# A change to a kernel

A Trainium2 kernel in raw Bass. Each change is traced through the code before it is run; then its result is given, and at the end why.

## The inputs

The reference program's inputs, by name, type and shape:

~~~text
x: float32 [8, 256, 144]
cond_1152: float32 [8, 144]
L0_cond_W_qkv: float32 [144, 432]
L0_cond_b_qkv: float32 [432]
L0_cond_W_proj: float32 [144, 144]
L0_cond_b_proj: float32 [144]
L0_cond_W_fc1: float32 [144, 576]
L0_cond_b_fc1: float32 [576]
L0_cond_W_fc2: float32 [576, 144]
L0_cond_b_fc2: float32 [144]
L0_cond_W_ada: float32 [144, 864]
L0_cond_b_ada: float32 [864]
L1_cond_P: float32 [144, 64]
L1_cond_W: float32 [2016, 144]
L1_cond_b: float32 [2016]
~~~

## The kernel

This version passes the check below. Parts that the changes do not touch are left out, as marked.

~~~python
from contextlib import ExitStack
import concourse.bass as bass
from concourse import mybir
F32 = mybir.dt.float32
BF16 = mybir.dt.bfloat16
ACT = mybir.ActivationFunctionType
ALU = mybir.AluOpType
AX = mybir.AxisListType
def cond_seq_program(nc, x, cond, w_qkv, b_qkv, w_proj, b_proj, w_fc1, b_fc1, w_fc2, b_fc2,
                     w_ada, b_ada, p_mat, w_rot, b_rot, out):
    B, L, C = x.shape
    H = 16
    D = C // H
    FF = w_fc1.shape[1]
    R = p_mat.shape[1]
    NV = w_rot.shape[0]
    LT = L // 128
    NT = B * LT
    CB = C - 128
    QC = 96
# ... lines 21 to 26 stand in the diff
    SQUARINGS = 14
    VR = 16
    VP = NV // VR
# ... lines 30 to 32 left out
    with ctx:
        def sb(name, shape, dt=F32):
            return ctx.enter_context(nc.sbuf_tensor(name, shape, dt))
# ... lines 36 to 41 left out
        ident = sb("ident", [128, 128])
        identb = sb("identb", [128, 128], BF16)
        half_i = sb("half_i", [R, B, R])
        ones_row = sb("ones_row", [1, 128])
# ... lines 46 to 52 stand in the diff
        wfc1_b = sb("wfc1_b", [CB + 1, FF])
        wfc2 = sb("wfc2", [97, FC, C])
        wada_a = sb("wada_a", [128, 6 * C])
        wada_b = sb("wada_b", [CB + 1, 6 * C])
        pa = sb("pa", [128, R])
        pbm = sb("pbm", [CB, R])
# ... lines 59 to 65 stand in the diff
        crec = sb("crec", [B, C])
        silu = sb("silu", [B, C + 1])
# ... lines 68 to 71 left out
        ms = sb("ms", [128, 2, 2 * C])
        vsb = wr[0:B, :, :].rearrange("b r k -> b (r k)")[:, 0:NV]
        up = sb("up", [R, B, R])
        aa = sb("aa", [R, B, 2, R])
# ... lines 76 to 81 stand in the diff
        gm = sb("gm", [R, 2 * R + 1])
        ew = sb("ew", [R, R])
        rp = sb("rp", [1, 1])
        linv = sb("linv", [R, R])
        linvT = sb("linvT", [R, R])
        pT = sb("pT", [R, C])
        qtu = sb("qtu", [R, C])
        qsq = sb("qsq", [R, C])
        qn = sb("qn", [R, 8])
# ... lines 91 to 100 stand in the diff
        mv = sb("mv", [128, NT, 2])
# ... lines 102 to 105 left out
        lnu = sb("lnu", [128, NT])
# ... lines 107 to 115 stand in the diff
        qs = sb("qs", [128, 2, H, L], BF16)
        ks = sb("ks", [128, 2, H, L], BF16)
        ve = sb("ve", [128, 2, LT, H, 32])
# ... lines 119 to 123 left out
        rden = sb("rden", [128, LT, H])
        otok = sb("otok", [128, LT, C + 1])
        oTa = sb("oTa", [128, L])
# ... lines 127 to 137 stand in the diff
        m7 = pb("m7", [128, 512])
        misc = {6: m6, 7: m7}
        S = {}
        def s(name):
            if name not in S:
                S[name] = sem(name)
            return S[name]
        A_STAGES = {"P": -1, "X": 0, "M": 1, "F": 2, "N": 3}
        A_USES = {6: [("qk01", "F"), ("tt0", "P"), ("qk2", "F"), ("oc", "P"), ("hT", "N"), ("nmT", "M")],
                  7: [("tt1", "P"), ("v", "M"), ("proj", "P"), ("oT0", "X"), ("oT1", "X"), ("oT2", "X"), ("oT3", "X")]}
        A_FIRST, A_LAST = -3, B
        B_STAGES = {"R": -1, "D": 0, "U": 1, "N": 2}
        B_USES = {6: [("x2T", "R"), ("hT", "N"), ("w", "R")], 7: [("fc2", "D"), ("z", "R")]}
        B_FIRST, B_LAST = -2, B
# ... lines 152 to 164 left out
            def filled(self, ins, name):
                ins.then_inc(s(f"bank{self.where[name][0]}_filled"), 1)
# ... lines 167 to 174 left out
            def drained(self, ins, name):
                ins.then_inc(s(f"bank{self.where[name][0]}_drained"), 1)
            def await_drain(self, eng, name, b):
                bank, k = self.at(name, b)
                eng.wait_ge(s(f"bank{bank}_drained"), k + 1)
        def settled(eng, name):
            eng.sem_inc(s(f"{name}_passed"), 1)
        UA = Shared(A_STAGES, A_USES, A_FIRST, {6: 0, 7: 0})
        UB = Shared(B_STAGES, B_USES, B_FIRST, {bank: (A_LAST - A_FIRST + 1) * len(names) for bank, names in A_USES.items()})
        def real(b):
            return not isinstance(b, int) or 0 <= b < B
        def later(b):
            return not isinstance(b, int) or b > 0
        def run(eng, first, last, lo, hi, turn):
            for t in range(first, lo):
                turn(t, t % 2)
            with eng.Fori(0, (hi - lo) // 2) as i:
                for u in range(2):
                    turn(i * 2 + (lo + u), (lo + u) % 2)
            for t in range(hi, last + 1):
                turn(t, t % 2)
        A_TURNS = (A_FIRST, A_LAST, 1, 5)
# ... lines 197 to 199 left out
        def _(sp):
# ... lines 201 to 216 left out
            sp.dma_start(wp_b[0:CB, :], w_proj[128:C, :]).then_inc(s("wp_loaded"), 16)
            sp.dma_start(wp_b[CB:CB + 1, :], b_proj.rearrange("(a n) -> a n", a=1)).then_inc(s("wp_loaded"), 16)
            sp.dma_start(wfc1_a[:, :], w_fc1[0:128, :]).then_inc(s("mlp_loaded"), 16)
            sp.dma_start(wfc1_b[0:CB, :], w_fc1[128:C, :]).then_inc(s("mlp_loaded"), 16)
# ... lines 221 to 226 stand in the diff
            for i, at in enumerate((2, 5)):
                sp.dma_start(gates[:, i, :, :], scr_ada[:, at * C:at * C + C].partition_broadcast(128)).then_inc(s("gates_loaded"), 16)
            sp.wait_ge(s("v_ready"), 4)
            sp.wait_ge(s("up_zeroed"), 1)
            at = 0
            for i in range(R - 1):
                n = R - 1 - i
                sp.dma_start(up[i:i + 1, :, i + 1:R], vsb[:, at:at + n], allow_slow_non_contiguous=(n == 1)).then_inc(s("up_loaded"), 16)
                at += n
            def modulation(b, slot, at, n):
                if later(n):
# ... lines 238 to 244 stand in the diff
            def turn_a(t, par):
                if real(t + 3):
                    modulation(t + 3, (par + 1) % 2, 0, t + 3)
                if real(t + 2):
                    b = t + 2
                    UA.await_drain(sp, "qk2", b)
                    settled(sp, "sp")
                    if later(b):
                        sp.wait_ge(s("stacks_loaded"), b * 96)
                        settled(sp, "sp")
                    sp.dma_start(scr_qk[0].rearrange("(c p) n -> p c n", p=QC), parts[:, 0, :, :]).then_inc(s("parts_written"), 16)
                    for i, name in enumerate(("mid_ready", "low_ready")):
                        sp.wait_ge(s(name), b + 1)
                        settled(sp, "sp")
                        sp.dma_start(scr_qk[i + 1].rearrange("(c p) n -> p c n", p=QC), parts[:, i + 1, :, :]).then_inc(s("parts_written"), 16)
                    sp.wait_ge(s("parts_written"), b * 48 + 48)
                    settled(sp, "sp")
                    if real(t):
                        sp.wait_ge(s("exp_done"), t * 8 + 10)
                        settled(sp, "sp")
                    qkv = scr_qk.rearrange("t (k d h) n -> t k d (h n)", k=2, d=D)
                    for stack, which, runs in ((qs, 0, Q_RUNS), (ks, 1, K_RUNS)):
                        row = 0
                        for part, n, repeat in runs:
                            src = qkv[part:part + n, which]
                            if repeat > 1:
                                src = src.to_broadcast([repeat, D, H * L])
                            rows = D * n * repeat
                            sp.dma_start(stack[row:row + rows, par, :, :].rearrange("p h l -> p (h l)"), src).then_inc(s("stacks_loaded"), 16)
                            row += rows
                if real(t + 1):
                    b = t + 1
                    UA.await_drain(sp, "nmT", b)
                    settled(sp, "sp")
                    sp.dma_start(qs[KS:KS + 2, (par + 1) % 2, :, :].rearrange("t h l -> t (h l)"), nmT[:, :]).then_inc(s("shift_loaded"), 16)
# ... lines 280 to 292 left out
        def _(pool):
            def zero_then_select(t, view, pattern, base, fill, name):
                nc.gpsimd.memset(t, 0.0).then_inc(s(name), 1)
                pool.wait_ge(s(name), 1)
                nc.gpsimd.affine_select(out=view, in_=view, compare_op=ALU.not_equal, fill=fill, base=base,
                                        pattern=pattern, channel_multiplier=1).then_inc(s(name), 1)
# ... lines 299 to 302 left out
            zero_then_select(gm[:, :], gm[:, R + 1:2 * R + 1], [[-1, R]], 0, 1.0, "gm_ready")
# ... lines 304 to 313 stand in the diff
            pool.wait_ge(s("stacks_zeroed"), 2)
# ... lines 315 to 317 left out
            pool.wait_ge(s("ve_zeroed"), 1)
# ... lines 319 to 361 stand in the diff
            act.sem_inc(s("exp_done"), 2)
# ... lines 363 to 365 left out
            nc.scalar.copy(siluT_a[:, :], ps[0][:, 0:B]).then_inc(s("siluT_ready"), 1)
# ... lines 367 to 372 left out
            for i in range(4):
                act.wait_ge(s("v_filled"), i + 1)
# ... lines 375 to 380 stand in the diff
                m = u.await_fill(act, "hT", b)
                if u is UA and (not isinstance(b, int) or b >= 2):
                    UA.await_drain(act, "v", b - 2)
# ... lines 384 to 390 stand in the diff
                    m = UA.await_fill(act, "qk01", b)
                    if later(b):
                        act.wait_ge(s("rest_ready"), b)
                        act.wait_ge(s("parts_written"), b * 48)
                    both = m[0:QC, :].rearrange("p (c l) -> p c l", c=2)
                    nc.scalar.copy(qk32[:, 0:2, :], both)
                    UA.drained(nc.scalar.copy(parts[:, 0, 0:2, :], both), "qk01")
                    m = UA.await_fill(act, "qk2", b)
                    nc.scalar.copy(qk32[:, 2, :], m[0:QC, 0:L])
                    UA.drained(nc.scalar.copy(parts[:, 0, 2, :], m[0:QC, 0:L]), "qk2")
                if real(t - 1):
                    m = UA.await_fill(act, "oc", t - 1)
                    nc.scalar.copy(oTa[:, :], m[:, 0:L])
                    UA.drained(nc.scalar.copy(oTb[:, :], m[0:CB + 1, L:2 * L]), "oc")
                def exps(g):
                    for mt in range(LT):
                        n = 2 * g + mt
                        act.wait_ge(s("scores_filled"), t * 8 + n + 1)
                        if mt == 0 and g >= 2:
                            UA.await_drain(act, f"oT{g - 2}", t)
                        nc.scalar.activation(pex[:, n % 4, :, :], pst[n % 2][:, :, :], ACT.Exp,
                                             scale=ATT_SCALE).then_inc(s("exp_done"), 1)
                def evac_oT(g):
                    m = UA.await_fill(act, f"oT{g}", t)
                    if g == 0 and later(t):
                        UA.await_drain(act, "tt1", t - 1)
                    UA.drained(nc.scalar.copy(oT[:, g, :], m[:, 0:L]), f"oT{g}")
                if real(t):
                    exps(0)
                    exps(1)
                    evac_oT(0)
                    exps(2)
                if real(t + 3):
                    evac_hT(UA, t + 3, (par + 1) % 2)
                if real(t):
                    evac_oT(1)
                    exps(3)
                    evac_oT(2)
                    evac_oT(3)
# ... lines 430 to 452 left out
        def _(dve):
            steps = [0]
            def then(ins, name="dve_step"):
                steps[0] += 1
                ins.then_inc(s("dve_step"), 1)
# ... lines 458 to 467 stand in the diff
            nc.vector.tensor_tensor(silu[:, 0:C], csb[:, :], crec[:, :], ALU.mult).then_inc(s("silu_ready"), 1)
# ... lines 469 to 478 left out
            def statistics(n):
# ... lines 480 to 489 left out
                then(nc.vector.tensor_tensor(lnu[:, :], lnt[:, :], lnv[:, :], ALU.mult))
                then(nc.vector.tensor_scalar(lnt[:, :], lnu[:, :], -0.5, 1.5, ALU.mult, ALU.add))
# ... lines 492 to 510 stand in the diff
            then(nc.vector.tensor_copy(qtu[:, :], pst[0][0:R, 0, 0:C]))
            then(nc.vector.tensor_tensor(qsq[:, :], qtu[:, :], qtu[:, :], ALU.mult))
            nc.vector.tensor_reduce(qn[:, 0:1], qsq[:, :], AX.X, ALU.add).then_inc(s("qn_ready"), 1)
# ... lines 514 to 518 left out
            then(nc.vector.tensor_tensor(qn[:, 6:7], qn[:, 5:6], qn[:, 2:3], ALU.mult))
            nc.vector.tensor_scalar(qt[:, :], qtu[:, :], qn[:, 6:7], None, ALU.mult).then_inc(s("qt_ready"), 1)
# ... lines 521 to 546 stand in the diff
            for i in range(2):
                nc.vector.tensor_scalar(aa[:, :, i, :], q0[:, :, :], (-1.0) ** i * 2.0 ** -SQUARINGS, None, ALU.mult).then_inc(s("aa_ready"), 1)
# ... lines 549 to 565 left out
            with dve.Fori(0, SQUARINGS) as j:
                for i in range(2):
                    dve.wait_ge(s("sq_filled"), j * 2 + i + 1)
                    e = ef[:, hB * i:hB * i + hB, :, :].rearrange("p b e n -> p (b e n)")
# ... lines 570 to 581 stand in the diff
                for t in range(LT):
                    i = b * LT + t
                    ins = nc.vector.tensor_scalar(hb[:, t, :], xin[:, bass.ds(i, 1), :].rearrange("p a c -> p (a c)"),
# ... lines 585 to 590 left out
            def turn_a(t, par):
# ... lines 592 to 599 left out
                def maxima(us):
                    for u in us:
                        k, lt = u // 2, u % 2
# ... lines 603 to 608 stand in the diff
                    if real(t - 1):
                        UA.await_drain(dve, "oT3", t - 1)
                    slot = (par + 1) % 2
                    UA.drained(nc.vector.tensor_copy(ve[:, slot, :, :, 0:D], m[:, 0:LT * C].rearrange("p (t h d) -> p t h d", t=LT, d=D)), "v")
                    maxima(range(4, 6))
                if real(t - 1):
# ... lines 615 to 627 stand in the diff
                    dve.wait_ge(s("max_done"), b * 16 + 18)
                    nc.vector.tensor_copy(nmb[:, :, 0, :], nm[:, :, :]).then_inc(s("shift_high"), 1)
                    dve.wait_ge(s("shift_high"), b + 1)
                    nc.vector.tensor_tensor(nmb[:, :, 1, :], nm[:, :, :], nmb[:, :, 0, :], ALU.subtract).then_inc(s("shift_ready"), 1)
                    m = UA.await_fill(dve, "nmT", b)
# ... lines 633 to 647 stand in the diff
                        dve.wait_ge(s("x2_ready"), t)
                    UB.drained(gated(m, t, 1), "fc2")
                if real(t - 1):
# ... lines 651 to 655 left out
                    slot = (par + 1) % 2
# ... lines 657 to 662 left out
        def _(pe):
# ... lines 664 to 690 left out
            for i in range(4):
                if i >= 2:
                    pe.wait_ge(s("v_ready"), i - 1)
                cols = slice(504 * i, 504 * i + 504)
# ... lines 695 to 697 left out
                mm(o, ones_row[0:1, 0:B], br[0:1, cols], start=False, stop=True).then_inc(s("v_filled"), 1)
            pe.wait_ge(s("p_loaded"), 32)
            tr(pst[1][0:R, 0, 0:128], pa[:, :], ident[:, :])
# ... lines 701 to 725 stand in the diff
            last.then_inc(s("upT_filled"), 1)
            pe.wait_ge(s("aa_ready"), 2)
            for b in range(B):
                last = mm(pst[1][0:R, b // 4, R * (b % 4):R * (b % 4) + R], aa[:, b, 1, :], aa[:, b, 0, :], start=True, stop=True)
# ... lines 730 to 734 left out
            for b in range(B):
                for e in range(2):
                    last = mm(ef_out(b, e), a2[:, b, :], qq[:, b, e, :], start=True, stop=True)
            last.then_inc(s("e0_filled"), 1)
            with pe.Fori(0, SQUARINGS) as j:
                for i in range(2):
                    pe.wait_ge(s("ef_step"), j * 2 + i + 1)
                    settled(pe, "pe")
                    for b in range(4 * i, 4 * i + 4):
# ... lines 744 to 758 stand in the diff
                    k = src.shape[2] - 128
                    last = tr(m[0:k, L + 128 * lt:L + 128 * lt + 128], src[:, lt, 128:128 + k], ident[:, :])
                return last
            def project(o, a, b, wa, wb):
# ... lines 763 to 771 stand in the diff
            pe.wait_ge(s("identb_ready"), 1)
            pe.wait_ge(s("wp_loaded"), 48)
            def turn_a(t, par):
# ... lines 775 to 779 left out
                def qk(name, chunks):
                    def make(b):
                        UA.await_drain(pe, "hT", b)
# ... lines 783 to 790 stand in the diff
                    def make(b):
                        UA.await_drain(pe, "oT3", b)
                        m = UA.claim(pe, f"tt{lt}", b)
                        for g in range(G):
                            last = tr(m[:, 128 * g:128 * g + 128], oT[:, g, 128 * lt:128 * lt + 128], ident[:, :])
                        UA.filled(last, f"tt{lt}")
                    use(f"tt{lt}", t - 1, make)
                def max_scores(us):
# ... lines 799 to 803 left out
                    for u in us:
                        k, lt = u // 2, u % 2
                        pe.wait_ge(s("max_done"), (t + 1) * 16 + u + 1)
                        for i in range(2):
                            hd = 2 * k + i
                            last = mm(ps[u % 2][:, L * i:L * i + L], qs[0:KS, slot, hd, 128 * lt:128 * lt + 128],
                                      ks[0:KS, slot, hd, :], start=True, stop=True)
                        last.then_inc(s("max_filled"), 1)
                def values(b):
                    slot = (par + 1) % 2
# ... lines 814 to 821 stand in the diff
                    m = UA.claim(pe, "oc", b)
                    UA.filled(two_chunks(m, otok), "oc")
                def projection(b):
                    UA.await_drain(pe, "oc", b)
                    m = UA.claim(pe, "proj", b)
                    for lt in range(LT):
                        rows = slice(128 * lt, 128 * lt + 128)
                        last = project(m[:, C * lt:C * lt + C], oTa[:, rows], oTb[:, rows], wp_a[:, :], wp_b[:, :])
# ... lines 830 to 884 left out
            run(pe, *A_TURNS, turn_a)
# ... lines 886 to 891 stand in the diff
                        make(b)
                    else:
                        UB.skip(pe, name, b)
                def up_projection():
                    b, slot = t + 1, (par + 1) % 2
                    if not real(b):
                        return
                    UB.await_drain(pe, "hT", b)
                    if not isinstance(b, int) or b >= 2:
                        pe.wait_ge(s("gelu_done"), b - 1)
# ... lines 902 to 908 stand in the diff
                    m = UB.claim(pe, "x2T", b)
                    UB.filled(two_chunks(m, x2c[:, (par + 1) % 2, :, :]), "x2T")
                def down_projection(b):
                    pe.wait_ge(s("gelu_done"), b + 1)
                    m = UB.claim(pe, "fc2", b)
                    for lt in range(LT):
                        for c in range(FC):
                            k = 97 if c == FC - 1 else 96
                            last = mm(m[:, C * lt:C * lt + C], gT[0:k, par, c, 128 * lt:128 * lt + 128], wfc2[0:k, c, :],
# ... lines 918 to 958 left out
~~~

## The check

Each version is built for the chip and then run in the instruction-level simulator with its race detector on. The run must end, and the outputs must be finite and agree with the reference within bounds. A version can fail by a data race, a semaphore race, a deadlock, NaN or inf, wrong values, a read of memory that it has not written, or a refusal by the build. The simulator fills memory that was never written with NaN and refuses most reads of bytes that still belong to an earlier tile.

## Change 1, to the kernel above

~~~diff
--- before.py
+++ after.py
@@ -21,6 +21,7 @@
     NQ = 2 * C // QC
     FC = FF // 96
     G = H // 4
+    SR = 6 * CB + 3
     KS = 96
     ATT_SCALE = float(D) ** -0.5
     ATT_EPS = 1e-6
@@ -46,7 +47,10 @@
         wqkv_a = sb("wqkv_a", [128, 3 * C])
         wqkv_b = sb("wqkv_b", [CB + 1, 3 * C])
         wqk_a = sb("wqk_a", [128, 2 * C])
-        wqk_b = sb("wqk_b", [CB + 1, 2 * C])
+        wqkv_r = sb("wqkv_r", [SR, 3 * C], BF16)
+        wfc1_r = sb("wfc1_r", [SR, FF], BF16)
+        wqk_r = sb("wqk_r", [SR, 2 * C], BF16)
+        wpart = sb("wpart", [CB + 1, 3, 3 * C + FF], BF16)
         wp_a = sb("wp_a", [128, C])
         wp_b = sb("wp_b", [CB + 1, C])
         wfc1_a = sb("wfc1_a", [128, FF])
@@ -59,7 +63,8 @@
         wr = sb("wr", [VP, VR, C])
         br = sb("br", [1, NV])
         wrT_a = sb("wrT_a", [128, NV])
-        wrT_b = sb("wrT_b", [CB, NV])
+        late = sb("late", [128, NV])
+        wrT_b = late[0:CB, :]
         csb = sb("csb", [B, C])
         cexp = sb("cexp", [B, C])
         cden = sb("cden", [B, C])
@@ -76,6 +81,7 @@
         a2 = sb("a2", [R, B, R])
         q0 = sb("q0", [R, B, R])
         qq = sb("qq", [R, B, 2, R])
+        wrest = qq[0:CB + 1, :, :, :].rearrange("p b t r -> p (b t r)")[:, 0:3 * C + FF]
         ef = sb("ef", [R, B, 2, R])
         efs = sb("efs", [R, B, R])
         fq = sb("fq", [R, B, C])
@@ -91,10 +97,15 @@
         qt = sb("qt", [R, C])
         qa = sb("qa", [128, R])
         qb = sb("qb", [CB, R])
-        sm = sb("sm", [R, 2, R + 1])
-        ew2 = sb("ew2", [R, 2, R])
-        sg = sb("sg", [1, R])
-        st1 = sb("st1", [1, 4])
+        q1 = sb("q1", [R, R])
+        q1m = sb("q1m", [R, R])
+        q1r = sb("q1r", [R, R])
+        q1u = sb("q1u", [R, R])
+        pm = sb("pm", [R, R])
+        sgn = sb("sgn", [R, 8])
+        srow = sb("srow", [R, R])
+        sdia = sb("sdia", [R, R])
+        scol = sb("scol", [R, 1])
         ss = sb("ss", [R, R])
         xin = sb("xin", [128, NT, C])
         bst = sb("bst", [128, NT, 6])
@@ -107,9 +118,11 @@
         rstd = sb("rstd", [128, NT])
         hb = sb("hb", [128, LT, C])
         hs = sb("hs", [128, LT, C])
-        h = sb("h", [128, LT, C + 1])
+        h = sb("h", [128, LT, C])
+        hr = sb("hr", [128, LT, SR], BF16)
+        hrest = sb("hrest", [128, LT, 2, CB])
         hTa = sb("hTa", [128, 2, L])
-        hTb = sb("hTb", [CB + 1, 2, L])
+        hTr = sb("hTr", [SR, 2, L], BF16)
         qk32 = sb("qk32", [QC, NQ, L])
         qkr = sb("qkr", [QC, NQ, L])
         parts = sb("parts", [QC, 3, NQ, L], BF16)
@@ -127,11 +140,11 @@
         oTb = sb("oTb", [CB + 1, L])
         res = sb("res", [128, LT, C])
         gT = pex[0:97, :, :, :].rearrange("p a b l -> p (a b) l")[:, 0:12, :].rearrange("p (s c) l -> p s c l", s=2)
-        x2Ta = sb("x2Ta", [128, L])
-        x2Tb = sb("x2Tb", [CB, L])
-        zT = sb("zT", [R, L])
-        x2c = sb("x2c", [128, 2, LT, C])
-        osb = sb("osb", [128, 2, LT, C])
+        x2Ta = late[:, 0:L]
+        x2Tb = late[0:CB, L:2 * L]
+        zT = late[0:R, 2 * L:3 * L]
+        x2c, osb = (late[:, at:at + 2 * LT * C].rearrange("p (s t c) -> p s t c", s=2, t=LT)
+                    for at in (3 * L, 3 * L + 2 * LT * C))
         ps = [pb(f"ps{i}", [128, 512]) for i in range(2)]
         pst = [pb(f"pst{i}", [128, 4, L]) for i in range(2)]
         m6 = pb("m6", [128, 512])
@@ -221,6 +234,11 @@
             sp.dma_start(wfc1_b[CB:CB + 1, :], b_fc1.rearrange("(a n) -> a n", a=1)).then_inc(s("mlp_loaded"), 16)
             sp.dma_start(wfc2[0:96, :, :], w_fc2.rearrange("(c p) n -> p c n", p=96)).then_inc(s("mlp_loaded"), 16)
             sp.dma_start(wfc2[96:97, FC - 1, :], b_fc2.rearrange("(a n) -> a n", a=1)).then_inc(s("mlp_loaded"), 16)
+            sp.wait_ge(s("wpart_ready"), 3)
+            for dst, at, n in ((wqkv_r, 0, 3 * C), (wfc1_r, 3 * C, FF)):
+                for i, part in enumerate((0, 1, 2, 0, 1, 0)):
+                    sp.dma_start(dst[CB * i:CB * i + CB, :], wpart[0:CB, part, at:at + n]).then_inc(s("wstack_loaded"), 16)
+                sp.dma_start(dst[6 * CB:SR, :], wpart[CB:CB + 1, :, at:at + n]).then_inc(s("wstack_loaded"), 16)
             sp.wait_ge(s("ada_ready"), 2)
             sp.dma_start(scr_ada, ada[:, :]).then_inc(s("ada_written"), 16)
             sp.wait_ge(s("ada_written"), 16)
@@ -238,7 +256,7 @@
                     sp.wait_ge(s("ms_loaded"), n * 16)
                     settled(sp, "sp")
                 if not isinstance(n, int) or n >= 2:
-                    sp.wait_ge(s("h_ready"), n - 1)
+                    sp.wait_ge(s("h_step"), n * 5 - 5)
                 settled(sp, "sp")
                 sp.dma_start(ms[:, slot, :], scr_ada[bass.ds(b, 1), at:at + 2 * C].rearrange("a n -> (a n)").partition_broadcast(128)
                              ).then_inc(s("ms_loaded"), 16)
@@ -304,10 +322,9 @@
             zero_then_select(ew[:, :], ew[:, :], [[-1, R]], -1, 1.0, "ew_ready")
             pool.wait_ge(s("ew_ready"), 2)
             nc.gpsimd.memset(ew[0:1, R - 1:R], 1.0).then_inc(s("ew_ready"), 1)
-            zero_then_select(ew2[:, :, :], ew2[:, :, :], [[0, 2], [-1, R]], -1, 1.0, "ew2_ready")
-            nc.gpsimd.memset(sm[:, :, :], 0.0).then_inc(s("sm_zeroed"), 1)
+            nc.gpsimd.memset(sgn[:, :], -1.0).then_inc(s("exponent_set"), 1)
             zero_then_select(half_i[:, :, :], half_i[:, :, :], [[0, B], [-1, R]], 0, 0.5, "half_ready")
-            nc.gpsimd.memset(h[:, :, C:C + 1], 1.0).then_inc(s("h_one"), 1)
+            nc.gpsimd.memset(hr[:, :, 6 * CB:SR], 1.0).then_inc(s("h_one"), 1)
             nc.gpsimd.memset(otok[:, :, C:C + 1], 1.0).then_inc(s("h_one"), 1)
             nc.gpsimd.memset(qs[:, :, :, :], 0.0).then_inc(s("stacks_zeroed"), 1)
             nc.gpsimd.memset(ks[0:KS, :, :, :], 0.0).then_inc(s("stacks_zeroed"), 1)
@@ -319,43 +336,35 @@
             nc.gpsimd.memset(ve[:, :, :, :, D:D + 1], 1.0).then_inc(s("ve_zeroed"), 1)
             pool.wait_ge(s("ident_ready"), 2)
             nc.gpsimd.tensor_copy(identb[:, :], ident[:, :]).then_inc(s("identb_ready"), 1)
-            pool.sem_inc(s("x1_ready"), 1)
+            pool.wait_ge(s("exponent_set"), 1)
+            pool.wait_ge(s("q_ready"), 2)
+            with pool.Fori(0, R) as j:
+                def step(ins, k):
+                    ins.then_inc(s("sign_step"), 1)
+                    pool.wait_ge(s("sign_step"), j * 11 + k)
+                    if k in (1, 3):
+                        settled(pool, "sign_step")
+                col = bass.ds(j, 1)
+                step(nc.gpsimd.tensor_tensor(q1m[:, :], q1[:, :], ident[0:R, col].to_broadcast([R, R]), ALU.mult), 1)
+                step(nc.gpsimd.partition_all_reduce(q1r[:, :], q1m[:, :], R, bass.bass_isa.ReduceOp.add), 2)
+                step(nc.gpsimd.tensor_copy(sgn[:, 1:2], q1r[:, col]), 3)
+                step(nc.gpsimd.tensor_scalar(sgn[:, 2:3], sgn[:, 1:2], 0.0, 0.5, ALU.is_ge, ALU.subtract), 4)
+                nc.gpsimd.tensor_tensor(pm[:, col], q1r[:, col], sgn[:, 2:3], ALU.add).then_inc(s("pivot_kept"), 1)
+                step(nc.gpsimd.tensor_tensor(sgn[:, 3:4], sgn[:, 1:2], sgn[:, 2:3], ALU.add), 5)
+                step(nc.gpsimd.tensor_tensor(sgn[:, 4:5], sgn[:, 3:4], sgn[:, 3:4], ALU.mult), 6)
+                step(nc.gpsimd.tensor_tensor(sgn[:, 5:6], sgn[:, 4:5], sgn[:, 0:1], ALU.pow), 7)
+                step(nc.gpsimd.tensor_tensor(sgn[:, 6:7], sgn[:, 5:6], sgn[:, 3:4], ALU.mult), 8)
+                step(nc.gpsimd.tensor_tensor(sgn[:, 7:8], q1[:, col], sgn[:, 6:7], ALU.mult), 9)
+                step(nc.gpsimd.tensor_tensor(q1u[:, :], q1r[:, :], sgn[:, 7:8].to_broadcast([R, R]), ALU.mult), 10)
+                step(nc.gpsimd.tensor_tensor(q1[:, :], q1[:, :], q1u[:, :], ALU.subtract), 11)
             def wide(v):
                 return v.unsqueeze(1).to_broadcast([128, LT, C])
-            def modulate(n, slot, u, b):
-                pool.wait_ge(s("normed"), n + 1)
-                pool.wait_ge(s("ms_loaded"), n * 16 + 16)
-                if later(n):
-                    pool.wait_ge(s("h_ready"), n)
-                nc.gpsimd.tensor_tensor(hs[:, :, :], hb[:, :, :], wide(ms[:, slot, C:2 * C]), ALU.mult).then_inc(s("scaled"), 1)
-                pool.wait_ge(s("scaled"), n + 1)
-                if later(b):
-                    u.await_drain(pool, "hT", b - 1)
-                nc.gpsimd.tensor_tensor(h[:, :, 0:C], hs[:, :, :], wide(ms[:, slot, 0:C]), ALU.add).then_inc(s("h_ready"), 1)
-            def turn_a(t, par):
-                if real(t + 2):
-                    b = t + 2
-                    UA.await_drain(pool, "qk2", b)
-                    nc.gpsimd.tensor_tensor(qkr[:, :, :], qk32[:, :, :], parts[:, 0, :, :], ALU.subtract).then_inc(s("rest_ready"), 1)
-                    pool.wait_ge(s("mid_ready"), b + 1)
-                    if later(b):
-                        pool.wait_ge(s("parts_written"), b * 48)
-                    nc.gpsimd.tensor_tensor(parts[:, 2, :, :], qkr[:, :, :], parts[:, 1, :, :], ALU.subtract).then_inc(s("low_ready"), 1)
-                if real(t + 3):
-                    modulate(t + 3, (par + 1) % 2, UA, t + 3)
-                if real(t - 1):
-                    UA.await_drain(pool, "proj", t - 1)
-                    xb = xin[:, bass.ds((t - 1) * LT, LT), :]
-                    nc.gpsimd.tensor_tensor(xb, xb, res[:, :, :], ALU.add).then_inc(s("x1_ready"), 1)
             def turn_b(t, par):
                 if real(t):
                     UB.await_drain(pool, "fc2", t)
                     if not isinstance(t, int) or t >= 2:
                         pool.wait_ge(s("out_ready"), t - 1)
                     nc.gpsimd.tensor_tensor(x2c[:, par, :, :], xin[:, bass.ds(t * LT, LT), :], res[:, :, :], ALU.add).then_inc(s("x2_ready"), 1)
-                if real(t + 2):
-                    modulate(t + 2 + B, par, UB, t + 2)
-            run(pool, *A_TURNS, turn_a)
             run(pool, *B_TURNS, turn_b)
         @block.scalar
         def _(act):
@@ -375,6 +384,12 @@
                 nc.scalar.copy(vsb[:, 504 * i:504 * i + 504], misc[6 + i % 2][0:B, 0:504]).then_inc(s("v_ready"), 1)
             act.wait_ge(s("lnv_ready"), 1)
             nc.scalar.activation(lns[:, :], lnv[:, :], ACT.Sqrt).then_inc(s("lns_ready"), 1)
+            act.wait_ge(s("gm_ready"), 2)
+            act.sem_inc(s("inv_step"), 1)
+            with act.Fori(0, R // 8) as i:
+                for u in range(8):
+                    act.wait_ge(s("elim_filled"), i * 16 + 2 * u + 2)
+                    nc.scalar.copy(gm[:, R + 1:2 * R + 1], pst[1][0:R, 0, 0:R]).then_inc(s("inv_step"), 1)
             act.wait_ge(s("qn_ready"), 1)
             nc.scalar.activation(qn[:, 1:2], qn[:, 0:1], ACT.Sqrt).then_inc(s("qn_root"), 1)
             def evac_hT(u, b, slot):
@@ -384,7 +399,7 @@
                 if u is UB and (not isinstance(b, int) or b >= 2):
                     act.wait_ge(s("fc1_filled"), b - 1)
                 nc.scalar.copy(hTa[:, slot, :], m[:, 0:L])
-                u.drained(nc.scalar.copy(hTb[:, slot, :], m[0:CB + 1, L:2 * L]), "hT")
+                u.drained(nc.scalar.copy(hTr[:, slot, :], m[0:SR, L:L + L // 2].bitcast(BF16)), "hT")
             def turn_a(t, par):
                 if real(t + 2):
                     b = t + 2
@@ -458,10 +473,11 @@
                 dve.wait_ge(s("dve_step"), steps[0])
             dve.sem_inc(s("max_done"), 2)
             dve.wait_ge(s("wqkv_loaded"), 48)
-            for src, dst in ((wqkv_a, wqk_a), (wqkv_b, wqk_b)):
+            def by_channel(src, dst):
                 for k in range(2):
                     nc.vector.tensor_copy(dst[:, C * k:C * k + C].rearrange("p (d h) -> p d h", h=H),
                                           src[:, C * k:C * k + C].rearrange("p (h d) -> p d h", d=D)).then_inc(s("wqk_ready"), 1)
+            by_channel(wqkv_a, wqk_a)
             dve.wait_ge(s("cexp_ready"), 1)
             then(nc.vector.tensor_scalar(cden[:, :], cexp[:, :], 1.0, None, ALU.add))
             then(nc.vector.reciprocal(crec[:, :], cden[:, :]))
@@ -492,19 +508,30 @@
                 then(nc.vector.tensor_tensor(rstd[:, :], lnt[:, :], lnr[:, :], ALU.mult))
             dve.wait_ge(s("x_loaded"), 32)
             statistics(1)
+            dve.wait_ge(s("wqkv_loaded"), 48)
+            dve.wait_ge(s("mlp_loaded"), 80)
+            for w, at, n in ((wqkv_b, 0, 3 * C), (wfc1_b, 3 * C, FF)):
+                cols = slice(at, at + n)
+                then(nc.vector.tensor_copy(wpart[:, 0, cols], w[:, :]))
+                then(nc.vector.tensor_tensor(wrest[:, cols], w[:, :], wpart[:, 0, cols], ALU.subtract))
+            then(nc.vector.tensor_copy(wpart[:, 1, :], wrest[:, :]))
+            nc.vector.tensor_tensor(wpart[:, 2, :], wrest[:, :], wpart[:, 1, :], ALU.subtract).then_inc(s("wpart_ready"), 3)
             dve.wait_ge(s("gm_ready"), 2)
             dve.wait_ge(s("gram_filled"), 1)
             then(nc.vector.tensor_copy(gm[:, 0:R], pst[0][0:R, 0, 0:R]))
-            nc.vector.tensor_copy(pT[:, :], pst[1][0:R, 0, 0:C]).then_inc(s("gm_step"), 1)
+            nc.vector.tensor_copy(pT[:, :], pst[1][0:R, 0, 0:C]).then_inc(s("pT_ready"), 1)
             dve.wait_ge(s("ew_ready"), 3)
-            with dve.Fori(0, R) as j:
-                dve.wait_ge(s("gm_step"), j + 1)
-                nc.vector.reciprocal(rp[:, :], gm[0:1, 0:1]).then_inc(s("pivot"), 1)
-                dve.wait_ge(s("pivot"), j + 1)
-                nc.vector.tensor_scalar(ew[0:1, 0:R - 1], gm[0:1, 1:R], rp[0:1, 0:1], -1.0, ALU.mult, ALU.mult).then_inc(s("ew_set"), 1)
-                dve.wait_ge(s("elim_filled"), j + 1)
-                nc.vector.tensor_copy(gm[:, 0:R], pst[0][0:R, 0, 1:R + 1])
-                nc.vector.tensor_copy(gm[:, R + 1:2 * R + 1], pst[0][0:R, 0, R + 1:2 * R + 1]).then_inc(s("gm_step"), 1)
+            then(nc.vector.reciprocal(rp[:, :], gm[0:1, 0:1]))
+            nc.vector.tensor_scalar(ew[0:1, 0:R - 1], gm[0:1, 1:R], rp[0:1, 0:1], -1.0, ALU.mult, ALU.mult).then_inc(s("ew_set"), 1)
+            with dve.Fori(0, R // 8) as i:
+                for u in range(8):
+                    state = pst[0][0:R, 0, 1:R + 1]
+                    dve.wait_ge(s("elim_filled"), i * 16 + 2 * u + 1)
+                    nc.vector.reciprocal(rp[:, :], state[0:1, 0:1]).then_inc(s("pivot"), 1)
+                    dve.wait_ge(s("elim_filled"), i * 16 + 2 * u + 2)
+                    nc.vector.tensor_copy(gm[:, 0:R], state)
+                    dve.wait_ge(s("pivot"), i * 8 + u + 1)
+                    nc.vector.tensor_scalar(ew[0:1, 0:R - 1], state[0:1, 1:R], rp[0:1, 0:1], -1.0, ALU.mult, ALU.mult).then_inc(s("ew_set"), 1)
             dve.wait_ge(s("linvT_filled"), 1)
             nc.vector.tensor_copy(linvT[:, :], pst[1][0:R, 0, 0:R]).then_inc(s("linvT_ready"), 1)
             dve.wait_ge(s("qtu_filled"), 1)
@@ -521,26 +548,7 @@
             dve.wait_ge(s("q_filled"), 1)
             then(nc.vector.tensor_copy(qa[:, :], pst[1][:, 0, 0:R]))
             nc.vector.tensor_copy(qb[:, :], pst[1][0:CB, 0, R:2 * R]).then_inc(s("q_ready"), 1)
-            dve.wait_ge(s("sm_zeroed"), 1)
-            dve.wait_ge(s("ew2_ready"), 2)
-            nc.vector.tensor_copy(sm[:, 0, 0:R], qa[0:R, :]).then_inc(s("sm_step"), 1)
-            nc.vector.tensor_copy(sm[:, 1, 0:R], qt[:, 0:R]).then_inc(s("sm_step"), 1)
-            with dve.Fori(0, R) as j:
-                dve.wait_ge(s("sm_step"), j * 2 + 2)
-                nc.vector.tensor_scalar(st1[0:1, 0:1], sm[0:1, 0, 0:1], 0.0, 2.0, ALU.is_ge, ALU.mult).then_inc(s("sign_step"), 1)
-                dve.wait_ge(s("sign_step"), j * 3 + 1)
-                nc.vector.tensor_scalar(sg[0:1, bass.ds(j, 1)], st1[0:1, 0:1], 1.0, None, ALU.subtract)
-                nc.vector.scalar_tensor_tensor(out=st1[0:1, 1:2], in0=sm[0:1, 0, 0:1], scalar=-1.0, in1=st1[0:1, 0:1],
-                                               op0=ALU.add, op1=ALU.add).then_inc(s("sign_step"), 1)
-                dve.wait_ge(s("sign_step"), j * 3 + 2)
-                nc.vector.reciprocal(st1[0:1, 2:3], st1[0:1, 1:2]).then_inc(s("sign_step"), 1)
-                dve.wait_ge(s("sign_step"), j * 3 + 3)
-                nc.vector.tensor_scalar(ew2[0:1, :, 0:R - 1], sm[0:1, :, 1:R], st1[0:1, 2:3], -1.0, ALU.mult, ALU.mult).then_inc(s("ew2_set"), 1)
-                dve.wait_ge(s("sign_filled"), j + 1)
-                nc.vector.tensor_copy(sm[:, :, 0:R], pst[0][0:R, 0:2, 1:R + 1]).then_inc(s("sm_step"), 2)
-            dve.sem_inc(s("signs_done"), 1)
-            dve.wait_ge(s("ss_filled"), 1)
-            then(nc.vector.tensor_copy(ss[:, :], pst[1][0:R, 0, 0:R]))
+            nc.vector.tensor_scalar(q1[:, :], qa[0:R, :], 0.5, None, ALU.mult).then_inc(s("q_ready"), 1)
             dve.wait_ge(s("upT_filled"), 1)
             upT = pst[0][0:R, 0:2, :].rearrange("p a (b n) -> p (a b) n", n=R)
             then(nc.vector.tensor_tensor(q0[:, :, :], up[:, :, :], upT, ALU.subtract))
@@ -570,12 +578,44 @@
                     nc.vector.scalar_tensor_tensor(out=e, in0=e, scalar=2.0, in1=pst[i][0:R, 0:2, :].rearrange("p a n -> p (a n)"),
                                                    op0=ALU.mult, op1=ALU.add).then_inc(s("ef_step"), 1)
             dve.wait_ge(s("ef_step"), 2 * SQUARINGS + 2)
-            nc.vector.tensor_tensor(efs[:, :, :], ef[:, :, 1, :], ss[:, :].unsqueeze(1).to_broadcast([R, B, R]), ALU.mult).then_inc(s("efs_ready"), 1)
-            for i in range(3):
-                n = min(3, B - 3 * i)
-                dve.wait_ge(s("fq_filled"), i + 1)
-                nc.vector.tensor_copy(fq[:, 3 * i:3 * i + n, :], pst[i % 2][0:R, 0:2, :].rearrange("p a l -> p (a l)")[:, 0:n * C]
-                                      .rearrange("p (b n) -> p b n", n=C)).then_inc(s("fq_ready"), 1)
+            def rotated_basis():
+                dve.wait_ge(s("pivot_kept"), R)
+                then(nc.vector.tensor_scalar(sdia[:, :], pm[:, :], 0.0, 2.0, ALU.is_ge, ALU.mult))
+                then(nc.vector.tensor_scalar(srow[:, :], sdia[:, :], 1.0, None, ALU.subtract))
+                then(nc.vector.tensor_tensor(sdia[:, :], srow[:, :], ident[0:R, 0:R], ALU.mult))
+                then(nc.vector.tensor_reduce(scol[:, :], sdia[:, :], AX.X, ALU.add))
+                then(nc.vector.tensor_scalar(ss[:, :], srow[:, :], scol[:, 0:1], None, ALU.mult))
+                nc.vector.tensor_tensor(efs[:, :, :], ef[:, :, 1, :], ss[:, :].unsqueeze(1).to_broadcast([R, B, R]), ALU.mult).then_inc(s("efs_ready"), 1)
+                for i in range(3):
+                    n = min(3, B - 3 * i)
+                    dve.wait_ge(s("fq_filled"), i + 1)
+                    nc.vector.tensor_copy(fq[:, 3 * i:3 * i + n, :], pst[i % 2][0:R, 0:2, :].rearrange("p a l -> p (a l)")[:, 0:n * C]
+                                          .rearrange("p (b n) -> p b n", n=C)).then_inc(s("fq_ready"), 1)
+            dve.wait_ge(s("wstack_loaded"), 14 * 16)
+            by_channel(wqkv_r, wqk_r)
+            def wide(v):
+                return v.unsqueeze(1).to_broadcast([128, LT, C])
+            def modulate(n, slot, u, b):
+                dve.wait_ge(s("normed"), n + 1)
+                dve.wait_ge(s("ms_loaded"), n * 16 + 16)
+                nc.vector.tensor_tensor(hs[:, :, :], hb[:, :, :], wide(ms[:, slot, C:2 * C]), ALU.mult).then_inc(s("scaled"), 1)
+                dve.wait_ge(s("scaled"), n + 1)
+                if later(b):
+                    u.await_drain(dve, "hT", b - 1)
+                nc.vector.tensor_tensor(h[:, :, :], hs[:, :, :], wide(ms[:, slot, 0:C]), ALU.add).then_inc(s("h_step"), 1)
+                rem = h[:, :, 128:C]
+                def stacked(first, count):
+                    return hr[:, :, CB * first:CB * (first + count)].rearrange("p t (i c) -> p t i c", c=CB)
+                def repeated(v, count):
+                    return v.unsqueeze(2).to_broadcast([128, LT, count, CB])
+                dve.wait_ge(s("h_step"), n * 5 + 1)
+                nc.vector.tensor_copy(stacked(0, 3), repeated(rem, 3)).then_inc(s("h_step"), 1)
+                dve.wait_ge(s("h_step"), n * 5 + 2)
+                nc.vector.tensor_tensor(hrest[:, :, 0, :], rem, hr[:, :, 0:CB], ALU.subtract).then_inc(s("h_step"), 1)
+                dve.wait_ge(s("h_step"), n * 5 + 3)
+                nc.vector.tensor_copy(stacked(3, 2), repeated(hrest[:, :, 0, :], 2)).then_inc(s("h_step"), 1)
+                dve.wait_ge(s("h_step"), n * 5 + 4)
+                nc.vector.tensor_tensor(hr[:, :, 5 * CB:6 * CB], hrest[:, :, 0, :], hr[:, :, 3 * CB:4 * CB], ALU.subtract).then_inc(s("h_step"), 1)
             def normalise(b, n):
                 if later(n):
                     dve.wait_ge(s("scaled"), n)
@@ -603,6 +643,16 @@
                         dve.wait_ge(s("max_filled"), (t + 1) * 16 + u + 1)
                         nc.vector.tensor_reduce(nm[:, lt, 2 * k:2 * k + 2], ps[u % 2][:, :].rearrange("p (h l) -> p h l", h=2),
                                                 AX.X, ALU.max, negate=True).then_inc(s("max_done"), 1)
+                if real(t + 2):
+                    b = t + 2
+                    UA.await_drain(dve, "qk2", b)
+                    nc.vector.tensor_tensor(qkr[:, :, :], qk32[:, :, :], parts[:, 0, :, :], ALU.subtract).then_inc(s("rest_ready"), 1)
+                    dve.wait_ge(s("rest_ready"), b + 1)
+                    if later(b):
+                        dve.wait_ge(s("parts_written"), b * 48)
+                    nc.vector.tensor_copy(parts[:, 1, :, :], qkr[:, :, :]).then_inc(s("mid_ready"), 1)
+                    dve.wait_ge(s("mid_ready"), b + 1)
+                    nc.vector.tensor_tensor(parts[:, 2, :, :], qkr[:, :, :], parts[:, 1, :, :], ALU.subtract).then_inc(s("low_ready"), 1)
                 if real(t + 1):
                     maxima(range(4))
                     m = UA.await_fill(dve, "v", t + 1)
@@ -615,13 +665,12 @@
                     m = UA.await_fill(dve, "proj", t - 1)
                     dve.wait_ge(s("x1_ready"), t)
                     UA.drained(gated(m, t - 1, 0), "proj")
-                if real(t + 2):
-                    dve.wait_ge(s("rest_ready"), t + 3)
-                    if later(t + 2):
-                        dve.wait_ge(s("parts_written"), (t + 2) * 48)
-                    nc.vector.tensor_copy(parts[:, 1, :, :], qkr[:, :, :]).then_inc(s("mid_ready"), 1)
+                    UA.await_drain(dve, "proj", t - 1)
+                    xb = xin[:, bass.ds((t - 1) * LT, LT), :]
+                    nc.vector.tensor_tensor(xb, xb, res[:, :, :], ALU.add).then_inc(s("x1_ready"), 1)
                 if real(t + 3):
                     normalise(t + 3, t + 3)
+                    modulate(t + 3, (par + 1) % 2, UA, t + 3)
                 if real(t + 1):
                     b = t + 1
                     maxima(range(6, 16))
@@ -633,15 +682,19 @@
                     if later(b):
                         dve.wait_ge(s("shift_loaded"), b * 16)
                     UA.drained(nc.vector.tensor_copy(nmT[:, :], m[0:2 * H, 0:L // 2].bitcast(BF16)), "nmT")
+            dve.sem_inc(s("x1_ready"), 1)
             dve.wait_ge(s("gates_loaded"), 32)
             dve.wait_ge(s("ve_zeroed"), 2)
+            dve.wait_ge(s("h_one"), 2)
             run(dve, *A_TURNS, turn_a)
             dve.wait_ge(s("x1_ready"), B + 1)
             statistics(2)
             nc.vector.memset(gT[96:97, :, :, :], 1.0).then_inc(s("gT_one"), 1)
+            rotated_basis()
             def turn_b(t, par):
                 if real(t + 2):
                     normalise(t + 2, t + 2 + B)
+                    modulate(t + 2 + B, par, UB, t + 2)
                 if real(t):
                     m = UB.await_fill(dve, "fc2", t)
                     if later(t):
@@ -701,25 +754,23 @@
             tr(pst[1][0:R, 0, 128:C], pbm[:, :], ident[0:CB, 0:CB])
             mm(pst[0][0:R, 0, 0:R], pa[:, :], pa[:, :], start=True, stop=False)
             mm(pst[0][0:R, 0, 0:R], pbm[:, :], pbm[:, :], start=False, stop=True).then_inc(s("gram_filled"), 1)
-            with pe.Fori(0, R) as j:
-                pe.wait_ge(s("ew_set"), j + 1)
-                settled(pe, "pe")
-                mm(pst[0][0:R, 0, 0:2 * R + 1], ew[:, :], gm[:, :], start=True, stop=True).then_inc(s("elim_filled"), 1)
-            pe.wait_ge(s("gm_step"), R + 1)
+            pe.wait_ge(s("pT_ready"), 1)
+            with pe.Fori(0, R // 8) as i:
+                for u in range(8):
+                    pe.wait_ge(s("ew_set"), i * 8 + u + 1)
+                    settled(pe, "pe")
+                    mm(pst[0][0:R, 0, 0:R + 1], ew[:, :], gm[:, 0:R + 1], start=True, stop=True).then_inc(s("elim_filled"), 1)
+                    pe.wait_ge(s("inv_step"), i * 8 + u + 1)
+                    settled(pe, "pe")
+                    mm(pst[1][0:R, 0, 0:R], ew[:, :], gm[:, R + 1:2 * R + 1], start=True, stop=True).then_inc(s("elim_filled"), 1)
+            pe.wait_ge(s("inv_step"), R + 1)
+            pe.wait_ge(s("ew_set"), R + 1)
             tr(pst[1][0:R, 0, 0:R], gm[:, R + 1:2 * R + 1], ident[0:R, 0:R]).then_inc(s("linvT_filled"), 1)
             pe.wait_ge(s("linvT_ready"), 1)
             mm(pst[0][0:R, 0, 0:C], linvT[:, :], pT[:, :], start=True, stop=True).then_inc(s("qtu_filled"), 1)
             pe.wait_ge(s("qt_ready"), 1)
             tr(pst[1][:, 0, 0:R], qt[:, 0:128], ident[0:R, 0:R])
             tr(pst[1][0:CB, 0, R:2 * R], qt[:, 128:C], ident[0:R, 0:R]).then_inc(s("q_filled"), 1)
-            with pe.Fori(0, R) as j:
-                pe.wait_ge(s("ew2_set"), j + 1)
-                settled(pe, "pe")
-                mm(pst[0][0:R, 0, 0:R + 1], ew2[:, 1, :], sm[:, 0, :], start=True, stop=True)
-                mm(pst[0][0:R, 1, 0:R + 1], ew2[:, 0, :], sm[:, 1, :], start=True, stop=True).then_inc(s("sign_filled"), 1)
-            pe.wait_ge(s("signs_done"), 1)
-            pe.wait_ge(s("sm_step"), 2 * R + 2)
-            mm(pst[1][0:R, 0, 0:R], sg[:, :], sg[:, :], start=True, stop=True).then_inc(s("ss_filled"), 1)
             pe.wait_ge(s("up_loaded"), 16 * (R - 1))
             for b in range(B):
                 last = tr(pst[0][0:R, b // 4, R * (b % 4):R * (b % 4) + R], up[:, b, :], ident[0:R, 0:R])
@@ -744,15 +795,16 @@
                         mm(ef_out(b, 0), ef[:, b, 1, :], ef[:, b, 0, :], start=True, stop=True)
                         last = mm(ef_out(b, 1), ef[:, b, 0, :], ef[:, b, 1, :], start=True, stop=True)
                     last.then_inc(s("sq_filled"), 1)
-            pe.wait_ge(s("efs_ready"), 1)
-            for i in range(3):
-                if i == 2:
-                    pe.wait_ge(s("fq_ready"), 1)
-                for b in range(3 * i, min(3 * i + 3, B)):
-                    o = pst[i % 2][0:R, 0:2, :].rearrange("p a l -> p (a l)")
-                    last = mm(o[:, C * (b - 3 * i):C * (b - 3 * i) + C], efs[:, b, :], qt[:, :], start=True, stop=True)
-                last.then_inc(s("fq_filled"), 1)
-            pe.wait_ge(s("fq_ready"), 3)
+            def rotate_basis():
+                pe.wait_ge(s("efs_ready"), 1)
+                for i in range(3):
+                    if i == 2:
+                        pe.wait_ge(s("fq_ready"), 1)
+                    for b in range(3 * i, min(3 * i + 3, B)):
+                        o = pst[i % 2][0:R, 0:2, :].rearrange("p a l -> p (a l)")
+                        last = mm(o[:, C * (b - 3 * i):C * (b - 3 * i) + C], efs[:, b, :], qt[:, :], start=True, stop=True)
+                    last.then_inc(s("fq_filled"), 1)
+                pe.wait_ge(s("fq_ready"), 3)
             def two_chunks(m, src):
                 for lt in range(LT):
                     tr(m[:, 128 * lt:128 * lt + 128], src[:, lt, 0:128], ident[:, :])
@@ -763,9 +815,12 @@
                 mm(o, a, wa, start=True, stop=False)
                 return mm(o, b, wb, start=False, stop=True)
             def transpose_h(u, b, n):
-                pe.wait_ge(s("h_ready"), n + 1)
+                pe.wait_ge(s("h_step"), n * 5 + 5)
                 m = u.claim(pe, "hT", b)
-                u.filled(two_chunks(m, h), "hT")
+                for lt in range(LT):
+                    tr(m[:, 128 * lt:128 * lt + 128], h[:, lt, 0:128], ident[:, :])
+                    last = tr(m[0:SR, L + 64 * lt:L + 64 * lt + 64].bitcast(BF16), hr[:, lt, :], identb[:, :])
+                u.filled(last, "hT")
             pe.wait_ge(s("h_one"), 2)
             pe.wait_ge(s("wqk_ready"), 4)
             pe.wait_ge(s("stacks_zeroed"), 3)
@@ -783,8 +838,8 @@
                         m = UA.claim(pe, name, b)
                         for c in chunks:
                             cols = slice(QC * c, QC * c + QC)
-                            last = project(m[0:QC, (c % 2) * L:(c % 2) * L + L], wqk_a[:, cols], wqk_b[:, cols],
-                                           hTa[:, par, :], hTb[:, par, :])
+                            last = project(m[0:QC, (c % 2) * L:(c % 2) * L + L], wqk_a[:, cols], wqk_r[:, cols],
+                                           hTa[:, par, :], hTr[:, par, :])
                         UA.filled(last, name)
                     use(name, t + 2, make)
                 def by_token(lt):
@@ -814,8 +869,8 @@
                     m = UA.claim(pe, "v", b)
                     for lt in range(LT):
                         rows = slice(128 * lt, 128 * lt + 128)
-                        last = project(m[:, C * lt:C * lt + C], hTa[:, slot, rows], hTb[:, slot, rows],
-                                       wqkv_a[:, 2 * C:3 * C], wqkv_b[:, 2 * C:3 * C])
+                        last = project(m[:, C * lt:C * lt + C], hTa[:, slot, rows], hTr[:, slot, rows],
+                                       wqkv_a[:, 2 * C:3 * C], wqkv_r[:, 2 * C:3 * C])
                     UA.filled(last, "v")
                 def channels(b):
                     UA.await_drain(pe, "tt1", b)
@@ -886,6 +941,7 @@
             pe.wait_ge(s("mlp_loaded"), 80)
             pe.wait_ge(s("gT_one"), 1)
             pe.wait_ge(s("exp_done"), 8 * B + 2)
+            rotate_basis()
             def turn_b(t, par):
                 def use(name, b, make):
                     if real(b):
@@ -902,7 +958,7 @@
                     for c in range(FC):
                         o = pst[slot][0:96, c, :] if c < 4 else ps[slot][0:96, L * (c - 4):L * (c - 4) + L]
                         cols = slice(96 * c, 96 * c + 96)
-                        last = project(o, wfc1_a[:, cols], wfc1_b[:, cols], hTa[:, slot, :], hTb[:, slot, :])
+                        last = project(o, wfc1_a[:, cols], wfc1_r[:, cols], hTa[:, slot, :], hTr[:, slot, :])
                     last.then_inc(s("fc1_filled"), 1)
                 def x2_channels(b):
                     pe.wait_ge(s("x2_ready"), b + 1)
~~~

### Trace

1. The diff, hunk by hunk.
 - New constant `SR = 6 * CB + 3`.
 - `wqk_b` gives way to bf16 `wqkv_r`, `wfc1_r`, `wqk_r`, `wpart`.
 - `wrT_b`, `x2Ta`, `x2Tb`, `zT`, `x2c`, `osb` become views of `late`; `wrest` is a view of `qq`.
 - `sm`, `ew2`, `sg`, `st1` give way to `q1`..`scol`; `h` loses its one column; `hr`, `hrest`, `hTr` are new.
 - SP: 14 DMAs on `wstack_loaded` behind `wpart_ready`; the `ms` wait moves to `h_step`.
 - Pool: the sign loop (`sign_step`, `pivot_kept`); `turn_a` and `modulate` leave it.
 - ACT: `inv_step` copies of `gm`; `hTr` evacuation.
 - DVE: weight splitting, a restructured elimination loop (`ew_set`, `pivot`, `elim_filled`), `rotated_basis`, `modulate`, and the q/k parts.
 - PE: elimination split over `pst[0]` and `pst[1]`; `rotate_basis` moved; bf16 transposes of `hr`; bf16 second matmuls.

2. Sizes. Four slices of 504 give NV = 2016 = 64*63/2, so R = 64. `SR` must fit 128 partitions; C = 144 gives D = 9, CB = 16, NQ = 3, SR = 99. Four batches per half suggest B = 8. With FF = 576, `wrest` needs 3*144+576 = 1008 columns, and `qq` offers 8*2*64 = 1024. `late` uses 768 + 576 + 576 = 1920 of 2016 columns. The gain of roughly 11 KiB per partition is mostly offset by about 11 KiB removed, so space hardly moves.

3. Do the aliases collide? `wrT_b` serves the rotation vector early; `x2c` is first written in `turn_b`, after `fc2`. `wrest` is last read by the op that increments `wpart_ready`; the later DVE chain with its waits precedes use of `qq`. The exact writer of `qq` is in left-out lines.

4. Weight stacking. The DVE waits `mlp_loaded` 80 = 5 DMAs of 16, all issued above SP's new wait, so no cycle appears there. Each split step goes through `then`, which waits. Two destinations times (6+1) DMAs = 14, matching `14 * 16`. Weight order (0,1,2,0,1,0) against `hr` order (0,0,0,1,1,2) gives the six products; the three bias rows meet three ones. `by_channel` increments `wqk_ready` twice per call, 4 in all, as PE waits.

5. Elimination ordering. Trip 0: `ew_set` is 1, PE writes `pst[0]` and `elim_filled` is 1; `inv_step` is 1 from ACT's `sem_inc`, so PE writes `pst[1]` and `elim_filled` is 2. The DVE takes the reciprocal at 1, and copies `gm[:, 0:R]` and writes `ew` only after 2, so neither matmul's operand is overwritten early. ACT copies the right half at 2 and makes `inv_step` 2. Middle trip k = 20: the waits are 41, 42, `pivot` 21, `ew_set` 21, `inv_step` 21; all match. The two tiles take two banks each, so the DVE reading `pst[0]` and PE writing `pst[1]` do not share one. `pT_ready` protects the first `pst[1]` write. Ordering closes.

6. Elimination values. How many reciprocals run? Before, the loop had R, each on the `gm` in force before its matmul. Now one runs before the loop and `R // 8` times 8 = 64 inside, 65 in all. The last, at i = 7, u = 7, follows `elim_filled` 127 and reads `state[0:1, 0:1]` after the 64th matmul. What is that element?

7. With `ew[p, p-1] = 1` and `ew[0, R-1] = 1`, one matmul gives row m = `gm[m+1] + ew[0,m] * gm[0]`, and row R-1 = the old row 0. `state` takes columns 1 to R, where column R of `gm` is the memset zero that nobody writes. Each trip therefore shifts every row left by one and brings in an exact zero. The first pivot row retires to row 63 on trip 0. Entering trip 63 it stands in row 1 after 63 shifts, with only column 0 possibly nonzero. Row 0, the last active row, also has zeros from column 1 on, so `ew[0,0]` is zero. The 64th matmul yields row 0 = row 1 plus zero times row 0; its columns 1 to 64 are all exactly zero.

8. Small case for control, R = 2, `gm = [[a,b],[b,c]]` and a zero column. Trip 0: rows `[b,c,0] - (b/a)[a,b,0]` and `[a,b,0]`; state `[[c-b²/a, 0],[b,0]]`. Trip 1: `ew[0,0] = 0`, rows `[b,0,0]` and `[c-b²/a,0,0]`; state all zero. The additional reciprocal is of 0.

9. So `nc.vector.reciprocal(rp[:, :], state[0:1, 0:1])` writes inf, and `tensor_scalar(ew[0:1, 0:R-1], state[0:1, 1:R], rp..., -1.0, ...)` computes 0 * inf = NaN into `ew`. Is either consumed? PE waits `ew_set` R+1 but then uses `gm`, not `ew`; ACT's right half was made with the earlier, finite `ew`. The outputs would stay finite; the non-finite values arise on the way, on every schedule.

10. Pool sign loop. `sgn[:, 2:3]` is plus or minus 0.5 with the sign of the pivot, so `sgn[:, 3:4]` has magnitude at least 0.5 and the power -1 of its square is finite. Eleven increments per trip match `j * 11 + k`. `pivot_kept` R covers `pm`. No zero division arises here.

11. bf16 transposes. `m[0:SR, L+64*lt : +64].bitcast(BF16)` is 128 elements, even and word-aligned; the Trainium skill's PSUM page says a transpose of 2-byte elements fills aligned words correctly in that form. ACT reads the same 128 words as 256 elements. Both operands of each second matmul are bf16.

12. Moved DVE work. `h_step` gains 5 per n: PE waits `n * 5 + 5`, SP `n * 5 - 5` for the slot of n-2. `x1_ready` starts at 1 and reaches B+1 = 9. `rest_ready`, `mid_ready`, `low_ready` keep b+1. PE's `rotate_basis` and DVE's `rotated_basis` both follow `turn_a`, and `pst` was freed by `exp_done` 8*B+2. PE's order of max scores is partly left out, so nothing is concluded from it.

13. Weighing. Ordering, space and operands show no fault in the printed lines. The one certain event is the 65th reciprocal of an exact zero, giving inf in `rp` and NaN in `ew`. The remaining doubt is whether the finite check looks at scratch values that nobody uses. Non-finite values on the way are the expected failure.

Verdict before the run: it produces NaN or inf (chance of passing: 27 in 100).

### Result

The version produced NaN or inf.

~~~text
NonfiniteError: rp has 1 nonfinite elements, 100%
~~~

## Trying a fix

Steps 6 to 9 found this fault. The single element of `rp` in the message is the result of the 65th reciprocal, taken of an exact zero after `elim_filled` 127. A repair omits that reciprocal and its `ew` update, yet still brings `ew_set` to R + 1 after the last `gm` copy.

~~~diff
--- before.py
+++ after.py
@@ -524,13 +524,19 @@
             then(nc.vector.reciprocal(rp[:, :], gm[0:1, 0:1]))
             nc.vector.tensor_scalar(ew[0:1, 0:R - 1], gm[0:1, 1:R], rp[0:1, 0:1], -1.0, ALU.mult, ALU.mult).then_inc(s("ew_set"), 1)
-            with dve.Fori(0, R // 8) as i:
+            state = pst[0][0:R, 0, 1:R + 1]
+            def advance(i, u):
+                dve.wait_ge(s("elim_filled"), i * 16 + 2 * u + 1)
+                nc.vector.reciprocal(rp[:, :], state[0:1, 0:1]).then_inc(s("pivot"), 1)
+                dve.wait_ge(s("elim_filled"), i * 16 + 2 * u + 2)
+                nc.vector.tensor_copy(gm[:, 0:R], state)
+                dve.wait_ge(s("pivot"), i * 8 + u + 1)
+                nc.vector.tensor_scalar(ew[0:1, 0:R - 1], state[0:1, 1:R], rp[0:1, 0:1], -1.0, ALU.mult, ALU.mult).then_inc(s("ew_set"), 1)
+            with dve.Fori(0, R // 8 - 1) as i:
                 for u in range(8):
-                    state = pst[0][0:R, 0, 1:R + 1]
-                    dve.wait_ge(s("elim_filled"), i * 16 + 2 * u + 1)
-                    nc.vector.reciprocal(rp[:, :], state[0:1, 0:1]).then_inc(s("pivot"), 1)
-                    dve.wait_ge(s("elim_filled"), i * 16 + 2 * u + 2)
-                    nc.vector.tensor_copy(gm[:, 0:R], state)
-                    dve.wait_ge(s("pivot"), i * 8 + u + 1)
-                    nc.vector.tensor_scalar(ew[0:1, 0:R - 1], state[0:1, 1:R], rp[0:1, 0:1], -1.0, ALU.mult, ALU.mult).then_inc(s("ew_set"), 1)
+                    advance(i, u)
+            for u in range(7):
+                advance(R // 8 - 1, u)
+            dve.wait_ge(s("elim_filled"), 2 * R)
+            nc.vector.tensor_copy(gm[:, 0:R], state).then_inc(s("ew_set"), 1)
             dve.wait_ge(s("linvT_filled"), 1)
             nc.vector.tensor_copy(linvT[:, :], pst[1][0:R, 0, 0:R]).then_inc(s("linvT_ready"), 1)
~~~

The looped and unrolled calls make 63 reciprocals, and the one before them makes 64, all of real pivots. `ew_set` still reaches 65: one before, 63 from `advance` and one from the last copy, which follows `elim_filled` 128. `pivot` ends at 63, and no printed line waits for 64. No buffer is added. The main risk is a second fault in the moved modulation, the sign loop or the bf16 path, none of which the failed run is known to have reached. Chance of passing: 70 in 100.

The patched version passed the check.

The pass confirms that the non-finite `rp` is gone and that the counts close; the patched version was not run on a chip. The patch is a cure and adds no wait on PE. It gives up nothing but the unused last pivot. The last `gm` copy has no printed reader and only carries `ew_set`. The forecast's "none of which the failed run is known to have reached" is false for the weight splitting, which precedes the elimination on DVE.

## Why change 1 failed

A reciprocal computed for the next matmul needs a next matmul. The rule comes from the code's arithmetic: each trip consumes one pivot, so after R matmuls none is left. Before the change, every reciprocal stood in the same trip as the matmul that used it.

A chip would likely lose nothing: PE transposes the right half of `gm`, made with the earlier finite `ew`, and no printed line reads the last `rp` or `ew` into a result. That is read from the code.

The trace in hindsight. The trace's forecast was right. Steps 6 to 9 decided it, and their numbers hold on recount, as does the R = 2 case. The result answers step 13's doubt only for `rp`, a scratch value that the `tensor_scalar` after it reads: the check looks at it. The NaN in `ew` from step 9 was not shown, since the message names only `rp`.

Step 2 is off in a size: "The gain of roughly 11 KiB" and "about 11 KiB removed" recount to 12,144 and 12,192 bytes per partition, about 11.9 KiB each. Its conclusion stands. Step 4 says "Each split step goes through `then`"; the last one, which writes `wpart[:, 2, :]`, does not, and increments `wpart_ready` by 3 instead. SP waits for that count before it reads `wpart`, so the step's conclusion holds. Steps 3 and 12 rest partly on left-out lines, the writer of `qq` and PE's order of the max scores, and say so. The patched version passed, so no second fault in those places was hidden from the check.

To carry over. When a loop is rearranged to prepare the next trip's pivot, count the divisions against the matmuls and work out by hand what the last prepared pivot divides by, even if no output depends on the result, since here the checker refused the scratch value `rp`, which the `tensor_scalar` after it reads.
